# A change to a kernel

A Trainium2 kernel in raw Bass for eight cores. Each change is traced through the code before it is run; then its result is given, and at the end why.

## The inputs

From the reference program:

~~~python
kernel_name = 'mk_conv_preact_d2_conv_nhwc256_b5a441'
_drawn_inputs = setup_inputs
def setup_inputs(seed: int = 0):
    np.random.seed(seed)
    _w = jnp.asarray
    def _rec_inputs():
        import jax
        import jax.numpy as jnp
        _gk = jax.random.key(seed)
        x = -8.268e-05 + 0.9999 * jax.random.normal(jax.random.fold_in(_gk, 1), (16, 112, 112, 256), jnp.float32)
        return x
    x = _rec_inputs()
    def _L0_conv_setup():
        import jax, jax.numpy as jnp
        import numpy as np
        @jax.custom_vjp
        def ste_sign(x):
            return jnp.where(x >= 0, jnp.ones((), x.dtype), -jnp.ones((), x.dtype))
        def _ste_fwd(x):
            return (ste_sign(x), x)
        def _ste_bwd(x, g):
            return (g * (jnp.abs(x) <= 1).astype(g.dtype),)
        ste_sign.defvjp(_ste_fwd, _ste_bwd)
        key = jax.random.key(seed)
        k1, k2 = jax.random.split(key)
        x = jax.random.normal(k1, (16, 112, 112, 256), dtype=jnp.float32)
        kernel = jax.random.normal(k2, (3, 3, 256, 1), dtype=jnp.float32) * 0.1
        return {'x': x, 'kernel': kernel}
    _L0_conv_all = _L0_conv_setup()
    _L0_conv_in = {k: v for k, v in _L0_conv_all.items() if k in ('kernel', )}
    del _L0_conv_all
    def _L1_conv_setup():
        import jax, jax.numpy as jnp
        import numpy as np
        @jax.custom_vjp
        def ste_sign(x):
            return jnp.where(x >= 0, jnp.ones((), x.dtype), -jnp.ones((), x.dtype))
        def _ste_fwd(x):
            return (ste_sign(x), x)
        def _ste_bwd(x, g):
            return (g * (jnp.abs(x) <= 1).astype(g.dtype),)
        ste_sign.defvjp(_ste_fwd, _ste_bwd)
        key = jax.random.key(seed)
        k1, k2 = jax.random.split(key)
        x = jax.random.normal(k1, (16, 112, 112, 256), dtype=jnp.float32)
        kernel = jax.random.normal(k2, (3, 3, 256, 1), dtype=jnp.float32) * 0.1
        return {'x': x, 'kernel': kernel}
    _L1_conv_all = _L1_conv_setup()
    _L1_conv_in = {k: v for k, v in _L1_conv_all.items() if k in ('kernel', )}
    del _L1_conv_all
    return {
        "x": x,
        "L0_conv_kernel": _L0_conv_in["kernel"],
        "L1_conv_kernel": _L1_conv_in["kernel"],
    }
def setup_inputs(seed=0):
    import zlib
    import numpy as np
    out = dict(_drawn_inputs(seed))
    spreads = {}
    factors = {}
    for name, (base, spread) in spreads.items():
        noise = np.random.default_rng([zlib.crc32(name.encode()), seed]).standard_normal(out[name].shape)
        drawn = base * np.exp(spread * noise) if base else spread * noise
        out[name] = jnp.asarray(drawn.astype(out[name].dtype))
    for name, factor in factors.items():
        out[name] = (out[name] * factor).astype(out[name].dtype)
    return out
~~~

## The kernel

This version passes the check below.

~~~python
from contextlib import ExitStack
import numpy as np
import concourse.bass as bass
from concourse import mybir
from concourse.bass_utils import run_bass_kernel_spmd
ALU = mybir.AluOpType
ACT = mybir.ActivationFunctionType
F32 = mybir.dt.float32
BF16 = mybir.dt.bfloat16
FP8 = mybir.dt.float8e4
U32 = mybir.dt.uint32
BYTE = mybir.dt.uint8
NCORES = 8
N, H, W, C = 16, 112, 112, 256
GROUP = 8
CC = C // NCORES
GROUPS = CC // GROUP
ITEMS = GROUPS * N
BLOCK = 4
BLOCKS = ITEMS // BLOCK
LAYERS = 2
TAPS = 3
M = 128
PITCH = H + 1
BAND_ROW = TAPS * PITCH
CHANNEL_BANDS = LAYERS * BAND_ROW
GAP = M - PITCH + 1
FIRST_BANDS = GROUP * CHANNEL_BANDS
OTHERS_AT = FIRST_BANDS + GAP
BANDS = CC * CHANNEL_BANDS + GAP
BAND_W = BANDS + GAP
ROW_W = M + BANDS + M
BAND_ROWS = CC * LAYERS
FIRST_ROWS = GROUP * LAYERS
COPIES = 28
BUFFERS = 7
SLOTS = 4
SLOT_PITCH = 128
MEAN1_AT = W
MEANS0_AT = W + 1
PAIR = 2
AHEAD = 3
HALF = GROUP // 2
SINGLE_BLOCKS = 3
SINGLE = SINGLE_BLOCKS * BLOCK
LEAD = 6
BEFORE_ROWS = 2
BEFORE_BANDS = 4
BEFORE_OTHERS = 8
GAIN_FROM = 3
BY_SCALAR = (1, 3)
COMPARE_LEAD = 3
WARM_UP = (40, 14, 4)
RING = 2
SUMS = 16
PAIRS = SUMS // PAIR
STORE_ITEMS = 2
HALVED = 2
CONSTANTS = 2 + 2 * LAYERS
DMA = 16
def sign_conv_kernel(nc, x, k, out):
    band_rows = nc.dram_tensor("band_rows", [COPIES, ROW_W], BYTE, kind="Internal").ap()
    with ExitStack() as ctx:
        def sb(name, shape, dt):
            return ctx.enter_context(nc.sbuf_tensor(name, shape, dt))
        def sem(name):
            return ctx.enter_context(nc.semaphore(name))
        blocks = sb("blocks", [H, BUFFERS, BLOCK, GROUP, W], F32)
        bands = sb("bands", [H + 1, BAND_W], FP8)
        signs = [sb(f"signs{layer}", [H + layer, RING, GROUP, W + 2], BF16) for layer in range(LAYERS)]
        unread = [sb(f"unread{layer}", [H, RING, GROUP, W], BF16) for layer in range(LAYERS)]
        pair_sums = sb("pair_sums", [H, PAIRS, 1 + PAIR], F32)
        other_totals = sb("other_totals", [H, SUMS], F32)
        means0 = sb("means0", [H, 2, PAIR], F32)
        conv_sums = sb("conv_sums", [H, SUMS], F32)
        compared = sb("compared", [H, GROUP, W], BF16)
        averager = sb("averager", [H, H], F32)
        idle = sb("idle", [H, M], BF16)
        taps = sb("taps", [BAND_ROWS, TAPS, TAPS], F32)
        tap_rows = sb("tap_rows", [BAND_ROWS, BAND_ROW + 1], FP8)
        zeros = sb("zeros", [COPIES, M], FP8)
        tap_sums = sb("tap_sums", [BAND_ROWS, 3, TAPS], F32)
        sum_rows = sb("sum_rows", [BAND_ROWS, BAND_ROW + 1], FP8)
        slots = ctx.enter_context(nc.psum_tensor("slots", [M, SLOTS, GROUP, SLOT_PITCH], F32))
        taps_loaded = sem("taps_loaded")
        idle_set = sem("idle_set")
        zeros_set = sem("zeros_set")
        taps_signed = sem("taps_signed")
        taps_placed = sem("taps_placed")
        tap_sums_ready = sem("tap_sums_ready")
        sum_rows_ready = sem("sum_rows_ready")
        first_rows_stored = sem("first_rows_stored")
        other_rows_stored = sem("other_rows_stored")
        first_bands = sem("first_bands")
        other_bands = sem("other_bands")
        sums_row = sem("sums_row")
        constants_set = sem("constants_set")
        first_loaded = [sem(f"first_loaded{i}") for i in range(SINGLE)]
        loaded = [sem(f"loaded{b}") for b in range(BUFFERS)]
        stored = [sem(f"stored{b}") for b in range(BUFFERS)]
        image_sum_ready = sem("image_sum_ready")
        conv_sum_ready = sem("conv_sum_ready")
        own_mean0_ready = sem("own_mean0_ready")
        means_ready = sem("means_ready")
        means0_taken = sem("means0_taken")
        sign_ready = [sem("sign0_ready"), sem("sign1_ready")]
        conv_ready = [sem("conv0_ready"), sem("conv1_ready")]
        added = sem("added")
        totals_ready = sem("totals_ready")
        compared_ready = sem("compared_ready")
        def item(i):
            b, j = divmod(i, BLOCK)
            return blocks[:, b % BUFFERS, j, :, :]
        def slot(i):
            return slots[0:H, i % SLOTS, :, 0:W]
        def carried(i):
            return (i + AHEAD) // PAIR if (i + AHEAD) % PAIR == 0 and i + AHEAD < ITEMS else None
        def taken(i):
            return i // PAIR - SLOTS // PAIR + 1
        def mean1_of(i):
            return slots[0:H, i % SLOTS, 0, MEAN1_AT:MEAN1_AT + 1]
        def carried_means0(i):
            return slots[0:H, i % SLOTS, 0, MEANS0_AT:MEANS0_AT + PAIR]
        def mean1_and_carried(i):
            return slots[0:H, i % SLOTS, 0, MEAN1_AT:MEANS0_AT + PAIR]
        def own_mean0(i):
            return slots[0:H, i % SLOTS, 0, MEANS0_AT:MEANS0_AT + 1]
        def mean0_of(i):
            return means0[:, i // PAIR % 2, i % PAIR:i % PAIR + 1]
        def by_scalar(i):
            return SINGLE <= i < ITEMS and i % BLOCK in BY_SCALAR
        def image_sum(i):
            return pair_sums[:, i // PAIR % PAIRS, 1 + i % PAIR:2 + i % PAIR]
        def conv_sum(i):
            return conv_sums[:, i % SUMS:i % SUMS + 1]
        def total_of(i):
            if carried(i) is not None:
                return pair_sums[:, carried(i) % PAIRS, 0:1]
            return other_totals[:, i % SUMS:i % SUMS + 1]
        def total_and_carried(i):
            return pair_sums[:, carried(i) % PAIRS, :]
        def sign_of(layer, i):
            return signs[layer][0:H, i % RING, :, 1:W + 1]
        def valid(i):
            return 0 <= i < ITEMS
        def store_items(b):
            return STORE_ITEMS if b + 1 < BLOCKS else 1
        def parts(i):
            return [slice(0, GROUP)] if i < ITEMS - HALVED else [slice(0, HALF), slice(HALF, GROUP)]
        def parts_before(i):
            return i + max(0, i - (ITEMS - HALVED))
        def store_rows(queue, first, end, at, signal):
            queue.dma_start(
                band_rows[:, M + at:M + at + (end - first) * BAND_ROW].rearrange("r (c t) -> c r t", c=end - first),
                tap_rows[first:end, 0:BAND_ROW].bitcast(BYTE).unsqueeze(1).broadcast_to([end - first, COPIES, BAND_ROW])
            ).then_inc(signal, DMA)
        def store_zeros(queue, at, count, signal):
            queue.dma_start(band_rows[:, at:at + count], zeros[:, 0:count].bitcast(BYTE)).then_inc(signal, DMA)
        def load_bands(queue, first, end, signal):
            for h in range(0, H, COPIES):
                src = bass.AP(band_rows.tensor, M + 1 - h + first, [[ROW_W - 1, COPIES], [1, end - first]])
                queue.dma_start(bands[h:h + COPIES, first:end].bitcast(BYTE), src).then_inc(signal, DMA)
        block = ctx.enter_context(nc.Block())
        @block.sync
        def _(sp):
            def load(b):
                if b >= BUFFERS:
                    sp.wait_ge(stored[b % BUFFERS], b // BUFFERS * (BLOCK // STORE_ITEMS) * DMA)
                sp.dma_start(blocks[:, b % BUFFERS, :, :, :], x[b]).then_inc(loaded[b % BUFFERS], DMA)
            def load_first(i):
                sp.dma_start(item(i), x[i // BLOCK, :, i % BLOCK, :, :]).then_inc(first_loaded[i], DMA)
            def store(i, items, channels):
                b, j = divmod(i, BLOCK)
                sp.dma_start(out[b, :, j:j + items, channels, :], blocks[:, b % BUFFERS, j:j + items, channels, :]
                             ).then_inc(stored[b % BUFFERS], DMA)
            def load_sums(first, end, at):
                end_at = at + (end - first) * BAND_ROW
                sp.dma_start(bands[H:H + 1, at:end_at].bitcast(BYTE).rearrange("p (c t) -> p c t", c=end - first),
                             sum_rows[first:end, 0:BAND_ROW].bitcast(BYTE)).then_inc(sums_row, DMA)
                sp.dma_start(bands[H:H + 1, end_at:end_at + GAP].bitcast(BYTE), zeros[0:1, 0:GAP].bitcast(BYTE)
                             ).then_inc(sums_row, DMA)
            for i in range(BEFORE_ROWS):
                load_first(i)
            sp.wait_ge(first_rows_stored, 3 * DMA)
            for i in range(BEFORE_ROWS, BEFORE_BANDS):
                load_first(i)
            sp.wait_ge(sum_rows_ready, 3)
            load_sums(0, FIRST_ROWS, 0)
            load_sums(FIRST_ROWS, BAND_ROWS, OTHERS_AT)
            sp.wait_ge(first_bands, H // COPIES * DMA)
            for i in range(BEFORE_BANDS, BEFORE_OTHERS):
                load_first(i)
            store_zeros(sp, ROW_W - M, M, other_rows_stored)
            store_rows(sp, FIRST_ROWS, BAND_ROWS, OTHERS_AT, other_rows_stored)
            for i in range(BEFORE_OTHERS, SINGLE):
                load_first(i)
            sp.wait_ge(other_rows_stored, 2 * DMA)
            load_bands(sp, OTHERS_AT, BAND_W, other_bands)
            for b in range(SINGLE_BLOCKS, BUFFERS):
                load(b)
            for b in range(BLOCKS):
                count = store_items(b)
                for i in range(b * BLOCK, (b + 1) * BLOCK, count):
                    for part, channels in enumerate(parts(i)):
                        sp.wait_ge(added, parts_before(i) + count + part)
                        store(i, count, channels)
                if b >= 1 and b - 1 + BUFFERS < BLOCKS:
                    load(b - 1 + BUFFERS)
            for b in range(BUFFERS):
                sp.wait_ge(stored[b], sum(len(parts(i)) for c in range(b, BLOCKS, BUFFERS)
                                          for i in range(c * BLOCK, (c + 1) * BLOCK, store_items(c))) * DMA)
        @block.gpsimd
        def _(pool):
            nc.gpsimd.memset(signs[1][96:H + 1, :, :, :], 1.0).then_inc(constants_set, 1)
            fills = [(signs[layer][0:H, :, :, edge:edge + 1], beside)
                     for layer, beside in enumerate((0.0, 0.5)) for edge in (0, W + 1)]
            fills += [(averager[:, :], 1.0 / (H * W * GROUP))]
            for count, (where, value) in enumerate(fills):
                pool.wait_ge(constants_set, count + 1)
                nc.gpsimd.memset(where, value).then_inc(constants_set, 1)
            for i in range(ITEMS):
                pool.wait_ge(conv_sum_ready, i + 1)
                if i >= SUMS:
                    pool.wait_ge(means_ready, i - SUMS + 1)
                nc.gpsimd.tensor_tensor(total_of(i), image_sum(i), conv_sum(i), ALU.subtract).then_inc(totals_ready, 1)
        @block.scalar
        def _(act):
            def sum_image(i):
                b, j = divmod(i, BLOCK)
                if i < SINGLE:
                    act.wait_ge(first_loaded[i], DMA)
                elif j == 0:
                    whole = sum(c % BUFFERS == b % BUFFERS for c in range(SINGLE_BLOCKS, b + 1))
                    act.wait_ge(loaded[b % BUFFERS], whole * DMA)
                if i >= SUMS:
                    act.wait_ge(means_ready, i - SUMS + 1)
                if i >= RING:
                    act.wait_ge(image_sum_ready, i - RING + 1)
                nc.scalar.activation(unread[0][:, i % RING, :, :], item(i), ACT.Copy,
                                     accum_out=image_sum(i)).then_inc(image_sum_ready, 1)
            def sum_conv(i):
                act.wait_ge(conv_ready[0], i + 1)
                if i >= SUMS:
                    act.wait_ge(means_ready, i - SUMS + 1)
                if i >= RING:
                    act.wait_ge(conv_sum_ready, i - RING + 1)
                nc.scalar.activation(unread[1][:, i % RING, :, :], slot(i), ACT.Copy,
                                     accum_out=conv_sum(i)).then_inc(conv_sum_ready, 1)
            def take_means(i):
                act.wait_ge(means_ready, i + 1)
                nc.scalar.copy(means0[:, carried(i) % 2, :], carried_means0(i)).then_inc(means0_taken, 1)
            def compare(i):
                act.wait_ge(means0_taken, taken(i))
                if any(map(by_scalar, range(i))):
                    act.wait_ge(sign_ready[0], max(filter(by_scalar, range(i))) + 1)
                nc.scalar.activation(compared[:, :, :], item(i), ACT.Sign, bias=mean0_of(i), scale=-1.0
                                     ).then_inc(compared_ready, 1)
            act.dma_start(taps[:, :, :], k.rearrange("c l a b -> (c l) a b")).then_inc(taps_loaded, DMA)
            act.wait_ge(zeros_set, 2)
            store_zeros(act, 0, M, first_rows_stored)
            store_zeros(act, M + FIRST_BANDS, GAP, first_rows_stored)
            act.wait_ge(taps_placed, TAPS)
            store_rows(act, 0, FIRST_ROWS, 0, first_rows_stored)
            sum_image(0)
            act.wait_ge(first_rows_stored, 3 * DMA)
            load_bands(act, 0, OTHERS_AT - 1, first_bands)
            summed = SLOTS
            for i in range(1, summed):
                sum_image(i)
            for i in range(ITEMS):
                if i >= 1 and carried(i - 1) is not None:
                    take_means(i - 1)
                sum_conv(i)
                end = min(summed + (1 if i < GAIN_FROM else 2), i + 1 + LEAD, ITEMS)
                for j in range(summed, end):
                    sum_image(j)
                summed = end
                if by_scalar(i + COMPARE_LEAD):
                    compare(i + COMPARE_LEAD)
        @block.vector
        def _(dve):
            nc.vector.memset(idle[:, :].bitcast(U32), 0).then_inc(idle_set, 1)
            nc.vector.memset(tap_rows[:, :].bitcast(U32), 0).then_inc(zeros_set, 1)
            nc.vector.memset(zeros[:, :].bitcast(U32), 0).then_inc(zeros_set, 1)
            dve.wait_ge(taps_loaded, DMA)
            nc.vector.tensor_scalar(taps[:, :, :], taps[:, :, :], 0.0, 0.5,
                                    ALU.is_ge, ALU.subtract).then_inc(taps_signed, 1)
            dve.wait_ge(taps_signed, 1)
            dve.wait_ge(zeros_set, 2)
            row = tap_rows[:, 0:BAND_ROW].rearrange("c (d t) -> c d t", d=TAPS)
            for dy in range(TAPS):
                nc.vector.tensor_scalar(row[:, :, TAPS - 1 - dy], taps[:, dy, :],
                                        -4.0, None, ALU.mult, saturate=False).then_inc(taps_placed, 1)
            upper, lower, whole = (tap_sums[:, s, :] for s in range(3))
            nc.vector.tensor_tensor(upper, taps[:, 0, :], taps[:, 1, :], ALU.add).then_inc(tap_sums_ready, 1)
            nc.vector.tensor_tensor(lower, taps[:, 1, :], taps[:, 2, :], ALU.add).then_inc(tap_sums_ready, 1)
            dve.wait_ge(tap_sums_ready, 2)
            nc.vector.tensor_tensor(whole, upper, taps[:, 2, :], ALU.add).then_inc(tap_sums_ready, 1)
            dve.wait_ge(tap_sums_ready, 3)
            sums = sum_rows[:, 0:BAND_ROW].rearrange("c (d t) -> c d t", d=TAPS)
            nc.vector.tensor_scalar(sums, whole.unsqueeze(2).broadcast_to([BAND_ROWS, TAPS, PITCH]),
                                    2.0, None, ALU.mult, saturate=False).then_inc(sum_rows_ready, 1)
            dve.wait_ge(sum_rows_ready, 1)
            nc.vector.tensor_scalar(sums[:, :, 0], lower, 2.0, None, ALU.mult,
                                    saturate=False).then_inc(sum_rows_ready, 1)
            nc.vector.tensor_scalar(sums[:, :, H - 1], upper, 2.0, None, ALU.mult,
                                    saturate=False).then_inc(sum_rows_ready, 1)
            dve.wait_ge(constants_set, CONSTANTS)
            def sign0(i):
                if i < SLOTS:
                    dve.wait_ge(own_mean0_ready, i + 1)
                else:
                    dve.wait_ge(means0_taken, taken(i))
                if i >= RING:
                    dve.wait_ge(conv_ready[0], i - RING + 1)
                if by_scalar(i):
                    dve.wait_ge(compared_ready, sum(map(by_scalar, range(i + 1))))
                    nc.vector.tensor_scalar(sign_of(0, i), compared[:, :, :], 0.0, 0.5,
                                            ALU.is_le, ALU.subtract).then_inc(sign_ready[0], 1)
                else:
                    mean = own_mean0(i) if i < SLOTS else mean0_of(i)
                    nc.vector.tensor_scalar(sign_of(0, i), item(i), mean, 0.5,
                                            ALU.is_ge, ALU.subtract).then_inc(sign_ready[0], 1)
            def bit1(i):
                dve.wait_ge(means_ready, i + 1)
                if i >= RING:
                    dve.wait_ge(conv_ready[1], i - RING + 1)
                nc.vector.scalar_tensor_tensor(sign_of(1, i), slot(i), mean1_of(i), item(i),
                                               ALU.add, ALU.is_le).then_inc(sign_ready[1], 1)
            def add(i):
                for part, channels in enumerate(parts(i)):
                    dve.wait_ge(conv_ready[1], parts_before(i) + 1 + part)
                    nc.vector.tensor_tensor(item(i)[:, channels, :], item(i)[:, channels, :], slot(i)[:, channels, :],
                                            ALU.subtract).then_inc(added, 1)
            for t in range(-1, ITEMS + 3):
                if valid(t + 1):
                    sign0(t + 1)
                if valid(t - 2):
                    bit1(t - 2)
                if valid(t - 3):
                    add(t - 3)
        @block.tensor
        def _(pe):
            def warm_up(count):
                for _ in range(count):
                    nc.tensor.matmul(slots[:, SLOTS - 1, 0, :], idle[:, :], idle[:, :], start=True, stop=True,
                                     skip_group_check=True)
            def bring_own_mean0(i):
                pe.wait_ge(image_sum_ready, i + 1)
                nc.tensor.matmul(own_mean0(i), averager[:, :], image_sum(i),
                                 start=True, stop=True, skip_group_check=True).then_inc(own_mean0_ready, 1)
            def means(i):
                pe.wait_ge(totals_ready, i + 1)
                if carried(i) is None:
                    where, what = mean1_of(i), total_of(i)
                else:
                    pe.wait_ge(image_sum_ready, (carried(i) + 1) * PAIR)
                    where, what = mean1_and_carried(i), total_and_carried(i)
                nc.tensor.matmul(where, averager[:, :], what,
                                 start=False, stop=True, skip_group_check=True).then_inc(means_ready, 1)
            def take_slot(i):
                if i >= SLOTS:
                    pe.wait_ge(added, i - SLOTS + 1)
            def conv(layer, i):
                g = i // N
                if i == 0:
                    pe.wait_ge(first_bands, H // COPIES * DMA)
                    if layer == 1:
                        pe.wait_ge(sums_row, 4 * DMA)
                elif i == N:
                    pe.wait_ge(other_bands, H // COPIES * DMA)
                pe.wait_ge(sign_ready[layer], i + 1)
                for c in range(GROUP):
                    for dx in range(TAPS):
                        at = (((g * GROUP + c) * LAYERS + layer) * TAPS + dx) * PITCH + (GAP if g else 0)
                        last = nc.tensor.matmul(
                            slots[:, i % SLOTS, c, 0:W], bands[0:H + layer, at:at + M],
                            signs[layer][:, i % RING, c, dx:dx + W],
                            start=(layer == 0 and c % HALF == 0 and dx == 0), stop=(layer == 1 and dx == TAPS - 1),
                            skip_group_check=True)
                    if layer == 1 and any(c + 1 == channels.stop for channels in parts(i)):
                        last.then_inc(conv_ready[1], 1)
                if layer == 0:
                    last.then_inc(conv_ready[0], 1)
            pe.wait_ge(idle_set, 1)
            warm_up(WARM_UP[0])
            pe.wait_ge(constants_set, CONSTANTS)
            for i in range(len(WARM_UP) - 1):
                bring_own_mean0(i)
                warm_up(WARM_UP[i + 1])
            for t in range(ITEMS + 3):
                if valid(t - 3):
                    conv(1, t - 3)
                if valid(t):
                    take_slot(t)
                    conv(0, t)
                if t + 2 < SLOTS:
                    bring_own_mean0(t + 2)
                if valid(t - 1):
                    means(t - 1)
def build_program():
    nc = bass.Bass("TRN2", target_bir_lowering=False)
    x = nc.dram_tensor("x", [BLOCKS, H, BLOCK, GROUP, W], F32, kind="ExternalInput").ap()
    k = nc.dram_tensor("k", [CC, LAYERS, TAPS, TAPS], F32, kind="ExternalInput").ap()
    out = nc.dram_tensor("out", [BLOCKS, H, BLOCK, GROUP, W], F32, kind="ExternalOutput").ap()
    sign_conv_kernel(nc, x, k, out)
    return nc
def kernel(x, L0_conv_kernel, L1_conv_kernel):
    x = np.asarray(x).reshape(N // BLOCK, BLOCK, H, W, NCORES, GROUPS, GROUP).transpose(4, 5, 0, 2, 1, 6, 3)
    x = np.ascontiguousarray(x).reshape(NCORES, BLOCKS, H, BLOCK, GROUP, W)
    k = np.stack([np.asarray(a).reshape(TAPS, TAPS, C).transpose(2, 0, 1)
                  for a in (L0_conv_kernel, L1_conv_kernel)], axis=1)
    in_maps = [{"x": x[c], "k": np.ascontiguousarray(k[c * CC:(c + 1) * CC])} for c in range(NCORES)]
    res = run_bass_kernel_spmd(build_program(), in_maps, core_ids=list(range(NCORES)))
    out = np.stack([res.results[c]["out"] for c in range(NCORES)])
    out = out.reshape(NCORES, GROUPS, N // BLOCK, H, BLOCK, GROUP, W).transpose(2, 4, 3, 6, 0, 1, 5)
    return np.ascontiguousarray(out).reshape(N, H, W, C)
~~~

## The check

Each version is built for the chip and then run in the instruction-level simulator with its race detector on. The run must end, and the outputs must be finite and agree with the reference within bounds. A version can fail by a data race, a semaphore race, a deadlock, NaN or inf, wrong values, a read of memory that it has not written, or a refusal by the build. The simulator fills memory that was never written with NaN and refuses most reads of bytes that still belong to an earlier tile. The race detector takes semaphore waits and drains, with what follows from them, as order. Queue order serves between TensorE's matmuls and transposes, except in the row-tile case below; on another engine it does not order a compute instruction's write after an earlier compute instruction's read, whatever the distance. It also counts as data races, when nothing orders them, two engines on one PSUM bank and 32-partition quadrant, reads included; two matmuls from different row tiles of one tiling mode into one bank and quadrant; and two Pool instructions in which different Q7 cores both read or both write the same 16 partitions, the cores being counted from each operand's start partition. A wait on an engine's compute instruction covers its earlier compute instructions. Most reads of SBUF or PSUM bytes last written under another tensor's name are refused, padding included.

## Change 1, to the kernel above

~~~diff
--- before.py
+++ after.py
@@ -34,29 +34,27 @@
 FIRST_ROWS = GROUP * LAYERS
 COPIES = 28
 BUFFERS = 7
-SLOTS = 4
-SLOT_PITCH = 128
-MEAN1_AT = W
-MEANS0_AT = W + 1
 PAIR = 2
-AHEAD = 3
-HALF = GROUP // 2
+PAIRS = ITEMS // PAIR
+BLOCK_PAIRS = BLOCK // PAIR
+SLOTS = 2
+SLOT_PITCH = 256
+MEAN1_AT = PAIR * W
+MEANS0_AT = MEAN1_AT + PAIR
+HALVES = 2
+HALF = GROUP // HALVES
+BANK_CHANNELS = 512 // SLOT_PITCH
 SINGLE_BLOCKS = 3
 SINGLE = SINGLE_BLOCKS * BLOCK
-LEAD = 6
+LEAD = 4
 BEFORE_ROWS = 2
 BEFORE_BANDS = 4
 BEFORE_OTHERS = 8
-GAIN_FROM = 3
-BY_SCALAR = (1, 3)
-COMPARE_LEAD = 3
 WARM_UP = (40, 14, 4)
 RING = 2
-SUMS = 16
-PAIRS = SUMS // PAIR
-STORE_ITEMS = 2
-HALVED = 2
-CONSTANTS = 2 + 2 * LAYERS
+SUMS = 8
+HALVED = 1
+CONSTANTS = 7
 DMA = 16
 def sign_conv_kernel(nc, x, k, out):
     band_rows = nc.dram_tensor("band_rows", [COPIES, ROW_W], BYTE, kind="Internal").ap()
@@ -67,12 +65,11 @@
             return ctx.enter_context(nc.semaphore(name))
         blocks = sb("blocks", [H, BUFFERS, BLOCK, GROUP, W], F32)
         bands = sb("bands", [H + 1, BAND_W], FP8)
-        signs = [sb(f"signs{layer}", [H + layer, RING, GROUP, W + 2], BF16) for layer in range(LAYERS)]
+        signs = [sb(f"signs{layer}", [H + 1, RING, GROUP, PAIR, W + 2], BF16) for layer in range(LAYERS)]
         unread = [sb(f"unread{layer}", [H, RING, GROUP, W], BF16) for layer in range(LAYERS)]
-        pair_sums = sb("pair_sums", [H, PAIRS, 1 + PAIR], F32)
-        other_totals = sb("other_totals", [H, SUMS], F32)
-        means0 = sb("means0", [H, 2, PAIR], F32)
-        conv_sums = sb("conv_sums", [H, SUMS], F32)
+        pair_sums = sb("pair_sums", [H, SUMS, 2 * PAIR], F32)
+        means0 = sb("means0", [H, SLOTS, PAIR], F32)
+        conv_sums = sb("conv_sums", [H, SUMS, PAIR], F32)
         compared = sb("compared", [H, GROUP, W], BF16)
         averager = sb("averager", [H, H], F32)
         idle = sb("idle", [H, M], BF16)
@@ -93,7 +90,8 @@
         other_rows_stored = sem("other_rows_stored")
         first_bands = sem("first_bands")
         other_bands = sem("other_bands")
-        sums_row = sem("sums_row")
+        first_sums = sem("first_sums")
+        other_sums = sem("other_sums")
         constants_set = sem("constants_set")
         first_loaded = [sem(f"first_loaded{i}") for i in range(SINGLE)]
         loaded = [sem(f"loaded{b}") for b in range(BUFFERS)]
@@ -101,54 +99,50 @@
         image_sum_ready = sem("image_sum_ready")
         conv_sum_ready = sem("conv_sum_ready")
         own_mean0_ready = sem("own_mean0_ready")
+        totals_ready = sem("totals_ready")
         means_ready = sem("means_ready")
         means0_taken = sem("means0_taken")
-        sign_ready = [sem("sign0_ready"), sem("sign1_ready")]
-        conv_ready = [sem("conv0_ready"), sem("conv1_ready")]
+        compared_ready = sem("compared_ready")
+        sign0_ready = sem("sign0_ready")
+        conv0_ready = sem("conv0_ready")
+        sign1_ready = sem("sign1_ready")
+        conv1_ready = sem("conv1_ready")
         added = sem("added")
-        totals_ready = sem("totals_ready")
-        compared_ready = sem("compared_ready")
+        def pair(p):
+            b, q = divmod(p, BLOCK_PAIRS)
+            return blocks[:, b % BUFFERS, q * PAIR:(q + 1) * PAIR, :, :]
         def item(i):
-            b, j = divmod(i, BLOCK)
-            return blocks[:, b % BUFFERS, j, :, :]
-        def slot(i):
-            return slots[0:H, i % SLOTS, :, 0:W]
-        def carried(i):
-            return (i + AHEAD) // PAIR if (i + AHEAD) % PAIR == 0 and i + AHEAD < ITEMS else None
-        def taken(i):
-            return i // PAIR - SLOTS // PAIR + 1
+            return pair(i // PAIR)[:, i % PAIR, :, :]
+        def channels_of(half):
+            return slice(half * HALF, (half + 1) * HALF)
+        def slot_of(i):
+            j = i % PAIR
+            return slots[0:H, i // PAIR % SLOTS, :, j * W:(j + 1) * W]
+        def means1_and_carried(p):
+            return slots[0:H, p % SLOTS, 0, MEAN1_AT:MEANS0_AT + PAIR]
+        def means1(p):
+            return slots[0:H, p % SLOTS, 0, MEAN1_AT:MEANS0_AT]
         def mean1_of(i):
-            return slots[0:H, i % SLOTS, 0, MEAN1_AT:MEAN1_AT + 1]
-        def carried_means0(i):
-            return slots[0:H, i % SLOTS, 0, MEANS0_AT:MEANS0_AT + PAIR]
-        def mean1_and_carried(i):
-            return slots[0:H, i % SLOTS, 0, MEAN1_AT:MEANS0_AT + PAIR]
-        def own_mean0(i):
-            return slots[0:H, i % SLOTS, 0, MEANS0_AT:MEANS0_AT + 1]
+            at = MEAN1_AT + i % PAIR
+            return slots[0:H, i // PAIR % SLOTS, 0, at:at + 1]
+        def carried_means0(p):
+            return slots[0:H, p % SLOTS, 0, MEANS0_AT:MEANS0_AT + PAIR]
         def mean0_of(i):
-            return means0[:, i // PAIR % 2, i % PAIR:i % PAIR + 1]
+            if i < SLOTS * PAIR:
+                return slots[0:H, i // PAIR, i % PAIR * BANK_CHANNELS, MEANS0_AT:MEANS0_AT + 1]
+            return means0[:, i // PAIR % SLOTS, i % PAIR:i % PAIR + 1]
+        def image_sums(p):
+            return pair_sums[:, (p - SLOTS) % SUMS, PAIR:2 * PAIR]
+        def image_sum(i):
+            return image_sums(i // PAIR)[:, i % PAIR:i % PAIR + 1]
         def by_scalar(i):
-            return SINGLE <= i < ITEMS and i % BLOCK in BY_SCALAR
-        def image_sum(i):
-            return pair_sums[:, i // PAIR % PAIRS, 1 + i % PAIR:2 + i % PAIR]
-        def conv_sum(i):
-            return conv_sums[:, i % SUMS:i % SUMS + 1]
-        def total_of(i):
-            if carried(i) is not None:
-                return pair_sums[:, carried(i) % PAIRS, 0:1]
-            return other_totals[:, i % SUMS:i % SUMS + 1]
-        def total_and_carried(i):
-            return pair_sums[:, carried(i) % PAIRS, :]
-        def sign_of(layer, i):
-            return signs[layer][0:H, i % RING, :, 1:W + 1]
-        def valid(i):
-            return 0 <= i < ITEMS
-        def store_items(b):
-            return STORE_ITEMS if b + 1 < BLOCKS else 1
-        def parts(i):
-            return [slice(0, GROUP)] if i < ITEMS - HALVED else [slice(0, HALF), slice(HALF, GROUP)]
-        def parts_before(i):
-            return i + max(0, i - (ITEMS - HALVED))
+            return SLOTS * PAIR <= i < ITEMS and i % PAIR == 1
+        def scalar_signs(i):
+            return sum(map(by_scalar, range(i)))
+        def sign_of(layer, i, channels):
+            return signs[layer][0:H, i // PAIR % RING, channels, i % PAIR, 1:W + 1]
+        def halved(p):
+            return p >= PAIRS - HALVED
         def store_rows(queue, first, end, at, signal):
             queue.dma_start(
                 band_rows[:, M + at:M + at + (end - first) * BAND_ROW].rearrange("r (c t) -> c r t", c=end - first),
@@ -160,36 +154,35 @@
             for h in range(0, H, COPIES):
                 src = bass.AP(band_rows.tensor, M + 1 - h + first, [[ROW_W - 1, COPIES], [1, end - first]])
                 queue.dma_start(bands[h:h + COPIES, first:end].bitcast(BYTE), src).then_inc(signal, DMA)
+        def load_sums(queue, first, end, at, signal):
+            end_at = at + (end - first) * BAND_ROW
+            queue.dma_start(bands[H:H + 1, at:end_at].bitcast(BYTE).rearrange("p (c t) -> p c t", c=end - first),
+                            sum_rows[first:end, 0:BAND_ROW].bitcast(BYTE)).then_inc(signal, DMA)
+            queue.dma_start(bands[H:H + 1, end_at:end_at + GAP].bitcast(BYTE), zeros[0:1, 0:GAP].bitcast(BYTE)
+                            ).then_inc(signal, DMA)
         block = ctx.enter_context(nc.Block())
         @block.sync
         def _(sp):
             def load(b):
                 if b >= BUFFERS:
-                    sp.wait_ge(stored[b % BUFFERS], b // BUFFERS * (BLOCK // STORE_ITEMS) * DMA)
+                    sp.wait_ge(stored[b % BUFFERS], b // BUFFERS * BLOCK_PAIRS * DMA)
                 sp.dma_start(blocks[:, b % BUFFERS, :, :, :], x[b]).then_inc(loaded[b % BUFFERS], DMA)
             def load_first(i):
                 sp.dma_start(item(i), x[i // BLOCK, :, i % BLOCK, :, :]).then_inc(first_loaded[i], DMA)
-            def store(i, items, channels):
-                b, j = divmod(i, BLOCK)
-                sp.dma_start(out[b, :, j:j + items, channels, :], blocks[:, b % BUFFERS, j:j + items, channels, :]
+            def store(p, channels):
+                b, q = divmod(p, BLOCK_PAIRS)
+                sp.dma_start(out[b, :, q * PAIR:(q + 1) * PAIR, channels, :], pair(p)[:, :, channels, :]
                              ).then_inc(stored[b % BUFFERS], DMA)
-            def load_sums(first, end, at):
-                end_at = at + (end - first) * BAND_ROW
-                sp.dma_start(bands[H:H + 1, at:end_at].bitcast(BYTE).rearrange("p (c t) -> p c t", c=end - first),
-                             sum_rows[first:end, 0:BAND_ROW].bitcast(BYTE)).then_inc(sums_row, DMA)
-                sp.dma_start(bands[H:H + 1, end_at:end_at + GAP].bitcast(BYTE), zeros[0:1, 0:GAP].bitcast(BYTE)
-                             ).then_inc(sums_row, DMA)
             for i in range(BEFORE_ROWS):
                 load_first(i)
             sp.wait_ge(first_rows_stored, 3 * DMA)
             for i in range(BEFORE_ROWS, BEFORE_BANDS):
                 load_first(i)
-            sp.wait_ge(sum_rows_ready, 3)
-            load_sums(0, FIRST_ROWS, 0)
-            load_sums(FIRST_ROWS, BAND_ROWS, OTHERS_AT)
             sp.wait_ge(first_bands, H // COPIES * DMA)
             for i in range(BEFORE_BANDS, BEFORE_OTHERS):
                 load_first(i)
+            sp.wait_ge(sum_rows_ready, 3)
+            load_sums(sp, FIRST_ROWS, BAND_ROWS, OTHERS_AT, other_sums)
             store_zeros(sp, ROW_W - M, M, other_rows_stored)
             store_rows(sp, FIRST_ROWS, BAND_ROWS, OTHERS_AT, other_rows_stored)
             for i in range(BEFORE_OTHERS, SINGLE):
@@ -198,31 +191,35 @@
             load_bands(sp, OTHERS_AT, BAND_W, other_bands)
             for b in range(SINGLE_BLOCKS, BUFFERS):
                 load(b)
-            for b in range(BLOCKS):
-                count = store_items(b)
-                for i in range(b * BLOCK, (b + 1) * BLOCK, count):
-                    for part, channels in enumerate(parts(i)):
-                        sp.wait_ge(added, parts_before(i) + count + part)
-                        store(i, count, channels)
-                if b >= 1 and b - 1 + BUFFERS < BLOCKS:
+            for p in range(PAIRS):
+                if halved(p):
+                    for half in range(HALVES):
+                        sp.wait_ge(added, HALVES * p + half + 1)
+                        store(p, channels_of(half))
+                else:
+                    sp.wait_ge(added, HALVES * (p + 1))
+                    store(p, slice(0, GROUP))
+                b, q = divmod(p, BLOCK_PAIRS)
+                if q == BLOCK_PAIRS - 1 and b >= 1 and b - 1 + BUFFERS < BLOCKS:
                     load(b - 1 + BUFFERS)
             for b in range(BUFFERS):
-                sp.wait_ge(stored[b], sum(len(parts(i)) for c in range(b, BLOCKS, BUFFERS)
-                                          for i in range(c * BLOCK, (c + 1) * BLOCK, store_items(c))) * DMA)
+                sp.wait_ge(stored[b], sum(HALVES if halved(p) else 1 for p in range(PAIRS)
+                                          if p // BLOCK_PAIRS % BUFFERS == b) * DMA)
         @block.gpsimd
         def _(pool):
-            nc.gpsimd.memset(signs[1][96:H + 1, :, :, :], 1.0).then_inc(constants_set, 1)
-            fills = [(signs[layer][0:H, :, :, edge:edge + 1], beside)
-                     for layer, beside in enumerate((0.0, 0.5)) for edge in (0, W + 1)]
-            fills += [(averager[:, :], 1.0 / (H * W * GROUP))]
-            for count, (where, value) in enumerate(fills):
-                pool.wait_ge(constants_set, count + 1)
-                nc.gpsimd.memset(where, value).then_inc(constants_set, 1)
-            for i in range(ITEMS):
-                pool.wait_ge(conv_sum_ready, i + 1)
-                if i >= SUMS:
-                    pool.wait_ge(means_ready, i - SUMS + 1)
-                nc.gpsimd.tensor_tensor(total_of(i), image_sum(i), conv_sum(i), ALU.subtract).then_inc(totals_ready, 1)
+            nc.gpsimd.memset(signs[0][96:H + 1, :, :, :, :], -1.0).then_inc(constants_set, 1)
+            nc.gpsimd.memset(signs[1][96:H + 1, :, :, :, :], 1.0).then_inc(constants_set, 1)
+            pool.wait_ge(constants_set, 2)
+            for layer, beside in enumerate((-0.5, 0.5)):
+                for edge in (0, W + 1):
+                    nc.gpsimd.memset(signs[layer][0:H, :, :, :, edge:edge + 1], beside).then_inc(constants_set, 1)
+            nc.gpsimd.memset(averager[:, :], 1.0 / (H * W * GROUP)).then_inc(constants_set, 1)
+            for p in range(PAIRS):
+                pool.wait_ge(conv_sum_ready, PAIR * (p + 1))
+                if p >= SUMS:
+                    pool.wait_ge(means_ready, p - SUMS + 1)
+                nc.gpsimd.tensor_tensor(pair_sums[:, p % SUMS, 0:PAIR], image_sums(p), conv_sums[:, p % SUMS, :],
+                                        ALU.subtract).then_inc(totals_ready, 1)
         @block.scalar
         def _(act):
             def sum_image(i):
@@ -232,27 +229,28 @@
                 elif j == 0:
                     whole = sum(c % BUFFERS == b % BUFFERS for c in range(SINGLE_BLOCKS, b + 1))
                     act.wait_ge(loaded[b % BUFFERS], whole * DMA)
-                if i >= SUMS:
-                    act.wait_ge(means_ready, i - SUMS + 1)
+                if i // PAIR >= SUMS:
+                    act.wait_ge(totals_ready, i // PAIR - SUMS + 1)
                 if i >= RING:
                     act.wait_ge(image_sum_ready, i - RING + 1)
                 nc.scalar.activation(unread[0][:, i % RING, :, :], item(i), ACT.Copy,
                                      accum_out=image_sum(i)).then_inc(image_sum_ready, 1)
             def sum_conv(i):
-                act.wait_ge(conv_ready[0], i + 1)
-                if i >= SUMS:
-                    act.wait_ge(means_ready, i - SUMS + 1)
+                p = i // PAIR
+                act.wait_ge(conv0_ready, p + 1)
+                if p >= SUMS:
+                    act.wait_ge(totals_ready, p - SUMS + 1)
                 if i >= RING:
                     act.wait_ge(conv_sum_ready, i - RING + 1)
-                nc.scalar.activation(unread[1][:, i % RING, :, :], slot(i), ACT.Copy,
-                                     accum_out=conv_sum(i)).then_inc(conv_sum_ready, 1)
-            def take_means(i):
-                act.wait_ge(means_ready, i + 1)
-                nc.scalar.copy(means0[:, carried(i) % 2, :], carried_means0(i)).then_inc(means0_taken, 1)
+                nc.scalar.activation(unread[1][:, i % RING, :, :], slot_of(i), ACT.Copy,
+                                     accum_out=conv_sums[:, p % SUMS, i % PAIR:i % PAIR + 1]).then_inc(conv_sum_ready, 1)
+            def take_means0(p):
+                act.wait_ge(means_ready, p + 1)
+                nc.scalar.copy(means0[:, p % SLOTS, :], carried_means0(p)).then_inc(means0_taken, 1)
             def compare(i):
-                act.wait_ge(means0_taken, taken(i))
-                if any(map(by_scalar, range(i))):
-                    act.wait_ge(sign_ready[0], max(filter(by_scalar, range(i))) + 1)
+                act.wait_ge(means0_taken, i // PAIR - SLOTS + 1)
+                if scalar_signs(i):
+                    act.wait_ge(sign0_ready, max(filter(by_scalar, range(i))) + 1)
                 nc.scalar.activation(compared[:, :, :], item(i), ACT.Sign, bias=mean0_of(i), scale=-1.0
                                      ).then_inc(compared_ready, 1)
             act.dma_start(taps[:, :, :], k.rearrange("c l a b -> (c l) a b")).then_inc(taps_loaded, DMA)
@@ -264,19 +262,23 @@
             sum_image(0)
             act.wait_ge(first_rows_stored, 3 * DMA)
             load_bands(act, 0, OTHERS_AT - 1, first_bands)
-            summed = SLOTS
+            act.wait_ge(sum_rows_ready, 3)
+            load_sums(act, 0, FIRST_ROWS, 0, first_sums)
+            summed = SLOTS * PAIR
             for i in range(1, summed):
                 sum_image(i)
-            for i in range(ITEMS):
-                if i >= 1 and carried(i - 1) is not None:
-                    take_means(i - 1)
-                sum_conv(i)
-                end = min(summed + (1 if i < GAIN_FROM else 2), i + 1 + LEAD, ITEMS)
-                for j in range(summed, end):
-                    sum_image(j)
+            for p in range(PAIRS):
+                for j in range(PAIR):
+                    sum_conv(p * PAIR + j)
+                end = min(summed + 2 * PAIR, (p + 1 + LEAD) * PAIR, ITEMS)
+                for i in range(summed, end):
+                    sum_image(i)
                 summed = end
-                if by_scalar(i + COMPARE_LEAD):
-                    compare(i + COMPARE_LEAD)
+                if p + SLOTS < PAIRS:
+                    take_means0(p)
+                    for i in range((p + SLOTS) * PAIR, (p + SLOTS + 1) * PAIR):
+                        if by_scalar(i):
+                            compare(i)
         @block.vector
         def _(dve):
             nc.vector.memset(idle[:, :].bitcast(U32), 0).then_inc(idle_set, 1)
@@ -307,97 +309,108 @@
                                     saturate=False).then_inc(sum_rows_ready, 1)
             dve.wait_ge(constants_set, CONSTANTS)
             def sign0(i):
-                if i < SLOTS:
-                    dve.wait_ge(own_mean0_ready, i + 1)
+                p = i // PAIR
+                if p >= RING:
+                    dve.wait_ge(conv0_ready, p - RING + 1)
+                if by_scalar(i):
+                    dve.wait_ge(compared_ready, scalar_signs(i + 1))
+                    nc.vector.tensor_scalar(sign_of(0, i, slice(0, GROUP)), compared[:, :, :], 0.0, 1.0,
+                                            ALU.is_le, ALU.subtract).then_inc(sign0_ready, 1)
                 else:
-                    dve.wait_ge(means0_taken, taken(i))
-                if i >= RING:
-                    dve.wait_ge(conv_ready[0], i - RING + 1)
-                if by_scalar(i):
-                    dve.wait_ge(compared_ready, sum(map(by_scalar, range(i + 1))))
-                    nc.vector.tensor_scalar(sign_of(0, i), compared[:, :, :], 0.0, 0.5,
-                                            ALU.is_le, ALU.subtract).then_inc(sign_ready[0], 1)
-                else:
-                    mean = own_mean0(i) if i < SLOTS else mean0_of(i)
-                    nc.vector.tensor_scalar(sign_of(0, i), item(i), mean, 0.5,
-                                            ALU.is_ge, ALU.subtract).then_inc(sign_ready[0], 1)
-            def bit1(i):
-                dve.wait_ge(means_ready, i + 1)
-                if i >= RING:
-                    dve.wait_ge(conv_ready[1], i - RING + 1)
-                nc.vector.scalar_tensor_tensor(sign_of(1, i), slot(i), mean1_of(i), item(i),
-                                               ALU.add, ALU.is_le).then_inc(sign_ready[1], 1)
-            def add(i):
-                for part, channels in enumerate(parts(i)):
-                    dve.wait_ge(conv_ready[1], parts_before(i) + 1 + part)
-                    nc.vector.tensor_tensor(item(i)[:, channels, :], item(i)[:, channels, :], slot(i)[:, channels, :],
-                                            ALU.subtract).then_inc(added, 1)
-            for t in range(-1, ITEMS + 3):
-                if valid(t + 1):
-                    sign0(t + 1)
-                if valid(t - 2):
-                    bit1(t - 2)
-                if valid(t - 3):
-                    add(t - 3)
+                    if p < SLOTS:
+                        dve.wait_ge(own_mean0_ready, i + 1)
+                    else:
+                        dve.wait_ge(means0_taken, p - SLOTS + 1)
+                    nc.vector.tensor_scalar(sign_of(0, i, slice(0, GROUP)), item(i), mean0_of(i), 1.0,
+                                            ALU.is_ge, ALU.subtract).then_inc(sign0_ready, 1)
+            def bit1(p, half):
+                dve.wait_ge(means_ready, p + 1)
+                if p >= RING:
+                    dve.wait_ge(conv1_ready, HALVES * (p - RING + 1))
+                channels = channels_of(half)
+                for i in range(p * PAIR, (p + 1) * PAIR):
+                    nc.vector.scalar_tensor_tensor(sign_of(1, i, channels), slot_of(i)[:, channels, :], mean1_of(i),
+                                                   item(i)[:, channels, :], ALU.add, ALU.is_le).then_inc(sign1_ready, 1)
+            def add(p, half):
+                dve.wait_ge(conv1_ready, HALVES * p + half + 1)
+                channels = channels_of(half)
+                where = pair(p)[:, :, channels, :]
+                taken = slots[0:H, p % SLOTS, channels, 0:PAIR * W].rearrange("h c (j w) -> h j c w", j=PAIR)
+                nc.vector.tensor_tensor(where, where, taken, ALU.subtract).then_inc(added, 1)
+            for i in range(SLOTS * PAIR):
+                sign0(i)
+            for p in range(PAIRS):
+                for half in range(HALVES):
+                    bit1(p, half)
+                if p + SLOTS < PAIRS:
+                    for i in range((p + SLOTS) * PAIR, (p + SLOTS + 1) * PAIR):
+                        sign0(i)
+                for half in range(HALVES):
+                    add(p, half)
         @block.tensor
         def _(pe):
             def warm_up(count):
                 for _ in range(count):
-                    nc.tensor.matmul(slots[:, SLOTS - 1, 0, :], idle[:, :], idle[:, :], start=True, stop=True,
+                    nc.tensor.matmul(slots[:, SLOTS - 1, GROUP - 1, 0:M], idle[:, :], idle[:, :], start=True, stop=True,
                                      skip_group_check=True)
             def bring_own_mean0(i):
                 pe.wait_ge(image_sum_ready, i + 1)
-                nc.tensor.matmul(own_mean0(i), averager[:, :], image_sum(i),
+                nc.tensor.matmul(mean0_of(i), averager[:, :], image_sum(i),
                                  start=True, stop=True, skip_group_check=True).then_inc(own_mean0_ready, 1)
-            def means(i):
-                pe.wait_ge(totals_ready, i + 1)
-                if carried(i) is None:
-                    where, what = mean1_of(i), total_of(i)
+            def means(p):
+                pe.wait_ge(totals_ready, p + 1)
+                if p + SLOTS < PAIRS:
+                    pe.wait_ge(image_sum_ready, (p + SLOTS + 1) * PAIR)
+                    where, what = means1_and_carried(p), pair_sums[:, p % SUMS, :]
                 else:
-                    pe.wait_ge(image_sum_ready, (carried(i) + 1) * PAIR)
-                    where, what = mean1_and_carried(i), total_and_carried(i)
+                    where, what = means1(p), pair_sums[:, p % SUMS, 0:PAIR]
                 nc.tensor.matmul(where, averager[:, :], what,
                                  start=False, stop=True, skip_group_check=True).then_inc(means_ready, 1)
-            def take_slot(i):
-                if i >= SLOTS:
-                    pe.wait_ge(added, i - SLOTS + 1)
-            def conv(layer, i):
-                g = i // N
-                if i == 0:
-                    pe.wait_ge(first_bands, H // COPIES * DMA)
+            def conv(layer, p):
+                g = p * PAIR // N
+                if layer == 0:
+                    if p == 0:
+                        pe.wait_ge(first_bands, H // COPIES * DMA)
+                        pe.wait_ge(first_sums, 2 * DMA)
+                    elif p * PAIR == N:
+                        pe.wait_ge(other_bands, H // COPIES * DMA)
+                        pe.wait_ge(other_sums, 2 * DMA)
+                    pe.wait_ge(sign0_ready, (p + 1) * PAIR)
+                for half in range(HALVES):
                     if layer == 1:
-                        pe.wait_ge(sums_row, 4 * DMA)
-                elif i == N:
-                    pe.wait_ge(other_bands, H // COPIES * DMA)
-                pe.wait_ge(sign_ready[layer], i + 1)
-                for c in range(GROUP):
-                    for dx in range(TAPS):
-                        at = (((g * GROUP + c) * LAYERS + layer) * TAPS + dx) * PITCH + (GAP if g else 0)
-                        last = nc.tensor.matmul(
-                            slots[:, i % SLOTS, c, 0:W], bands[0:H + layer, at:at + M],
-                            signs[layer][:, i % RING, c, dx:dx + W],
-                            start=(layer == 0 and c % HALF == 0 and dx == 0), stop=(layer == 1 and dx == TAPS - 1),
-                            skip_group_check=True)
-                    if layer == 1 and any(c + 1 == channels.stop for channels in parts(i)):
-                        last.then_inc(conv_ready[1], 1)
+                        pe.wait_ge(sign1_ready, (HALVES * p + half + 1) * PAIR)
+                    elif p >= SLOTS:
+                        pe.wait_ge(added, HALVES * (p - SLOTS) + half + 1)
+                    for c in range(half * HALF, (half + 1) * HALF):
+                        for dx in range(TAPS):
+                            at = (((g * GROUP + c) * LAYERS + layer) * TAPS + dx) * PITCH + (GAP if g else 0)
+                            last = nc.tensor.matmul(
+                                slots[:, p % SLOTS, c, 0:PAIR * W], bands[:, at:at + M],
+                                signs[layer][:, p % RING, c, :, dx:dx + W],
+                                start=(layer == 0 and c % BANK_CHANNELS == 0 and dx == 0),
+                                stop=(layer == 1 and dx == TAPS - 1), skip_group_check=True)
+                    if layer == 1:
+                        last.then_inc(conv1_ready, 1)
                 if layer == 0:
-                    last.then_inc(conv_ready[0], 1)
+                    last.then_inc(conv0_ready, 1)
             pe.wait_ge(idle_set, 1)
             warm_up(WARM_UP[0])
             pe.wait_ge(constants_set, CONSTANTS)
-            for i in range(len(WARM_UP) - 1):
-                bring_own_mean0(i)
-                warm_up(WARM_UP[i + 1])
-            for t in range(ITEMS + 3):
-                if valid(t - 3):
-                    conv(1, t - 3)
-                if valid(t):
-                    take_slot(t)
-                    conv(0, t)
-                if t + 2 < SLOTS:
-                    bring_own_mean0(t + 2)
-                if valid(t - 1):
-                    means(t - 1)
+            bring_own_mean0(0)
+            warm_up(WARM_UP[1])
+            bring_own_mean0(1)
+            warm_up(WARM_UP[2])
+            conv(0, 0)
+            bring_own_mean0(2)
+            bring_own_mean0(3)
+            conv(0, 1)
+            means(0)
+            for p in range(PAIRS):
+                conv(1, p)
+                if p + 1 < PAIRS:
+                    means(p + 1)
+                if p + SLOTS < PAIRS:
+                    conv(0, p + SLOTS)
 def build_program():
     nc = bass.Bass("TRN2", target_bir_lowering=False)
     x = nc.dram_tensor("x", [BLOCKS, H, BLOCK, GROUP, W], F32, kind="ExternalInput").ap()
~~~

### Trace

1. The diff, hunk by hunk.
   - Constants: PAIR becomes the unit, SLOTS 2, SLOT_PITCH 256, BANK_CHANNELS 2, MEAN1_AT 224, MEANS0_AT 226, SUMS 8, LEAD 4.
   - Buffers: both `signs` get H+1 rows and a PAIR dim. `pair_sums` is [112,8,4], `conv_sums` [112,8,2], and `other_totals` is gone.
   - Semaphores: `sums_row` splits into `first_sums` and `other_sums`; the sign and conv semaphores are renamed.
   - Helpers: slot, mean and sum addressing goes per pair.
   - sync: stores go per pair, and the first sums row moves to the scalar queue.
   - gpsimd: a row of -1.0 under layer 0, edges of -0.5, one subtract per pair.
   - scalar: `sum_conv` per item, `take_means0(p)` at the end of a trip, and `compare`.
   - vector: `sign0`, then `bit1` and `add` by halves, in a new order.
   - tensor: matmuls of 224 columns, halves in `conv`, new order of `means`.

2. PSUM map. `slots` is 2*8*256*4 = 16384 bytes, the whole 16 KiB. Two channels fill a 2 KiB bank, so slot 0 is banks 0-3 and slot 1 is banks 4-7. Columns 224..227 of channel 0, holding the means, lie in the slot's first bank. One matmul writes 224 fp32 inside one bank.

3. Accumulation bits. `start` is set at c = 0, 2, 4, 6 with dx = 0, once per bank. It clears the bits of columns 224..227 too, and the matmuls afterwards set only 0..223 and 256..479. `means(p)` with `start=False` therefore overwrites those four columns. Channel 1, 3, 5 or 7 has clear bits and overwrites at its first tap. This agrees with the Trainium skill's PSUM page.

4. Start-up. `bring_own_mean0` uses banks 0, 1, 4, 5 for items 0..3, and the warm-up writes bank 7. `conv(0,0)` waits for `sign0_ready` 2, so both scalar reads of banks 0 and 1 are over. `conv(0,1)` waits for 4. No collision there.

5. Does the new layer 0 arithmetic hold? A bit less 1 gives 0 or -1. The band is -4k and the sums row is 2*sum(k) times -1, so each tap gives -4k(b-1) - 2k = -4k(b-0.5). At a side edge, -4k*(-0.5) - 2k = 0. The values match the earlier version.

6. Pool constants: two memsets at partition 96 go to different tensors, and the four edge fills wait for 2. With the averager the count is 2+4+1 = 7, equal to CONSTANTS. Sums rows: the scalar queue loads channels of the first group and signals `first_sums` 2*16; sync does likewise for the rest. `conv` waits for both.

7. Can it stall? `means(0)` needs `image_sum_ready` 6. ACT has done 4, then in trip p=0 it does `sum_conv` 0 and 1 and images up to min(8,10) = 8. `take_means0(0)` comes after those, so no cycle. PE trip 0: `conv(1,0)`, `means(1)`, then `conv(0,2)` waiting for `sign0_ready` 6 and `added` 1. DVE trip 0: `bit1(0,*)`, `sign0` 4 and 5, `add(0,*)`. It advances. At p=30 and p=31 both carried branches are skipped.

8. Reuse of `pair_sums`: images of pair 10 go to row 0, columns 2:4, after `totals_ready` 3. Total 2 depends on `conv0_ready` 3, which PE signals after `means(0)` read row 0. Matmuls complete in program order, so that read is ordered.

9. Who reads slot p's first bank after `means(p)`? On ACT: `act.wait_ge(means_ready, p + 1)` then `nc.scalar.copy(means0[:, p % SLOTS, :], carried_means0(p))`, which reads columns 226:228 of channel 0. On DVE: `bit1(p, 0)` has `dve.wait_ge(means_ready, p + 1)` and reads `slot_of(i)[:, 0:4, :]` together with `mean1_of(i)`. For p=0 both touch bank 0, all four quadrants of partitions 0:112. Is one ordered before the other?

10. The waits in front of `bit1(0,0)`: `means_ready` 1 and, through `sign0(0..3)`, `own_mean0_ready`. None follows `take_means0(0)`. The DVE wait on `means0_taken` 1 stands in `sign0(4)`, after both `bit1` calls. In the other direction nothing that ACT waits for before the copy is from `sign1_ready`. In the earlier code `sign0(t+1)` came before `bit1(t-2)` and its `taken` wait covered the copy: for i=1, `sign0(4)` waits for 1 and precedes `bit1(1)`. The new order loses that. A middle trip, p=10: `bit1(10)` knows `means0_taken` 10 from `sign0` of pair 11, while the copy of p=10 raises it to 11. Again unordered. Two readers on one bank and quadrant count as a collision, and the PSUM page says so for ScalarE against VectorE reads.

11. A second pair of accesses. `conv(1,0)` half 0 waits for `sign1_ready` (0+0+1)*2 = 2, satisfied by the two half-0 `bit1` instructions. It then writes channels 0..3, banks 0 and 1. Meanwhile `bit1(0,1)` reads channels 4..7 from banks 2 and 3, but its scalar `mean1_of(i)` is in channel 0, bank 0. Nothing makes PE wait for sign1 instructions 3 and 4 before half 0. A PE write meets a DVE read of the bank on every pair. The copy by ACT is equally unordered with this write.

12. Do the halves of `add` collide? `add(0,0)` reads banks 0 and 1 after conv1 value 1, while half 1 writes banks 2 and 3. `conv(0,2)` half 0 waits for `added` 1, and half 1 for 2. These are closed by their waits.

13. Weighing: values, counts and progress hold up. The missing orders in steps 10 and 11 recur on each pair, starting with p=0, where ACT and DVE are released by the same `means_ready` increment. The forecast is a PSUM bank conflict on the slot's first bank, reported as a data race.

Verdict before the run: it fails with a data race (chance of passing: 4 in 100).

### Result

The version failed with a data race.

~~~text
PsumBankConflict: PSUM bank conflict (core 0): DVE READ(slots) and the earlier Activation READ(slots) both use PSUM bank 0, partitions 0-31, and nothing orders them: the earlier instruction is Activation instruction #21 and engine DVE is only synchronized with Activation instructions through #18.
Prior Instruction I-306 : ACT TensorCopy out=[dt.float32@means0_set:[[4, 112], [1, 2]]] in=[dt.float32@slots_set+226:[[4096, 112], [1, 2]]]  update:S[means0_taken]++1
Current Instruction I-896 : DVE TensorScalarPtr out=[dt.bfloat16@signs1_set+1:[[3648, 112], [228, 4], [1, 112]]] in=[dt.float32@slots_set:[[4096, 112], [256, 4], [1, 112]], dt.float32@slots_set+224:[[4096, 112], [1, 1]], dt.float32@blocks_set:[[25088, 112], [1, 448]]] op0=AluOpType.add reverse0=False op1=AluOpType.is_le reverse1=False apply_transpose=False is_tensor_scalar_addr=False is_scalar_tensor_tensor=True is_tensor_tensor_scan=False negate_second_output=False  update:S[sign1_ready]++1
~~~

## Trying a fix

Steps 9 and 10 found this: Activation #21 (I-306) is the copy in `take_means0(0)`, I-896 is `bit1(0, 0)`, both reading bank 0. A repair can put `bit1` after the copy, and must close step 11's PE write against the half-1 `mean1_of` read too.

~~~diff
--- before.py
+++ after.py
@@ -326,4 +326,6 @@
             def bit1(p, half):
                 dve.wait_ge(means_ready, p + 1)
+                if p + SLOTS < PAIRS:
+                    dve.wait_ge(means0_taken, p + 1)
                 if p >= RING:
                     dve.wait_ge(conv1_ready, HALVES * (p - RING + 1))
@@ -379,5 +381,5 @@
                 for half in range(HALVES):
                     if layer == 1:
-                        pe.wait_ge(sign1_ready, (HALVES * p + half + 1) * PAIR)
+                        pe.wait_ge(sign1_ready, HALVES * (p + 1) * PAIR)
                     elif p >= SLOTS:
                         pe.wait_ge(added, HALVES * (p - SLOTS) + half + 1)
~~~

`bit1(p, half)` now follows ACT's copy, and `conv(1, p)` follows all four sign instructions of the pair, so bank 0 is free before PE writes. The copy needs nothing from `bit1(p, half)`: its images, totals and means come earlier, and pairs 30 and 31 skip the wait. The count HALVES * (p + 1) * PAIR is exactly what DVE has signalled by then. A different hidden race or a value error remains the main risk. Chance of passing: 88 in 100.

The patched version passed the check.

The pass confirms both waits together: neither was run alone, and the patched version was not run on a chip. The patch cures both conflicts; the wait in `conv` gives up overlap of layer 1's half-0 matmuls with `bit1(p, 1)`. Copying `mean1_of`'s columns to SBUF in `take_means0`, for every pair, would likely keep it. "bank 0 is free before PE writes" holds for even p; for odd p it is bank 4.

## Why change 1 failed

The check and the Trainium skill's PSUM page forbid two engines unordered on one bank and quadrant, reads included. Before the change, `sign0(4)` waited for the copy ahead of `bit1(1)`, and `conv(1, i)` waited for the one `bit1(i)`. The page measured an error and wrong data for ScalarE-read beside VectorE-read, so a chip is harmed when they overlap; this kernel was not run on one.

The trace in hindsight. The forecast of a data race on the slot's first bank was right, and step 10 decided it. Step 11's second fault is also real in the code, though no message shows it: the run stopped at the first one, and the patched version closes both at once.

Step 13 is false in "The missing orders in steps 10 and 11 recur on each pair": the ACT copy runs only where `p + SLOTS < PAIRS`, that is p = 0 to 29, so step 10's conflict does not arise at p = 30 and 31. Step 11's DVE and PE conflict does recur on all 32.

To carry over. When a change reorders an engine's work or splits it into halves, list every PSUM operand, the one-column scalar included, by bank and quadrant, and find a wait ordering it against each other engine's access there, reads against reads too.
